# A change to a kernel

A Trainium2 kernel in raw Bass. Each change is traced through the code before it is run; then its result is given, and at the end why.

## The inputs

The reference program's inputs, by name, type and shape:

~~~text
L0_attn_x: float32 [2, 512, 256]
L0_attn_Wq: float32 [2048, 256]
L0_attn_Wk: float32 [2048, 256]
L0_attn_Wv: float32 [2048, 256]
L0_attn_Wo: float32 [256, 2048]
L0_ffn_router_w: float32 [32, 256]
L0_ffn_gate_w: float32 [32, 96, 256]
L0_ffn_up_w: float32 [32, 96, 256]
L0_ffn_down_w: float32 [32, 256, 96]
L1_attn_w_norm: float32 [256]
L1_attn_W_in: float32 [256, 1024]
L1_attn_conv_w: float32 [4, 512]
L1_attn_conv_b: float32 [512]
L1_attn_W_xp: float32 [512, 160]
L1_attn_W_dt: float32 [128, 512]
L1_attn_b_dt: float32 [512]
L1_attn_A_log: float32 [512, 16]
L1_attn_D: float32 [512]
L1_attn_W_out: float32 [512, 256]
L1_ffn_gate_cp: float32 [2033]
L1_ffn_up_cp: float32 [2033]
L1_ffn_down_cp: float32 [2033]
L2_attn_nu_log: float32 [32]
L2_attn_theta_log: float32 [32]
L2_attn_B_re: float32 [32, 256]
L2_attn_B_im: float32 [32, 256]
L2_attn_C_re: float32 [256, 32]
L2_attn_C_im: float32 [256, 32]
L2_attn_D: float32 [256]
L2_ffn_lut: float32 [16]
L2_ffn_gate_idx: int32 [688, 256]
L2_ffn_up_idx: int32 [688, 256]
L2_ffn_down_idx: int32 [256, 688]
L3_attn_w_q: float32 [256, 2048]
L3_attn_b_q: float32 [2048]
L3_attn_w_k: float32 [256, 2048]
L3_attn_b_k: float32 [2048]
L3_attn_w_v: float32 [256, 2048]
L3_attn_b_v: float32 [2048]
L3_attn_w_o: float32 [2048, 256]
L3_attn_b_o: float32 [256]
L3_ffn_router_scale: float32 [256]
L3_ffn_gate_w: float32 [256, 8]
L3_ffn_gate_up: float32 [8, 256, 512]
L3_ffn_down: float32 [8, 256, 256]
L3_ffn_per_expert_scale: float32 [8]
~~~

## The kernel

This version passes the check below. Parts that the changes do not touch are left out, as marked.

~~~python
from contextlib import ExitStack
import numpy as np
import concourse.bass as bass
from concourse import mybir
FP32 = mybir.dt.float32
FP32R = mybir.dt.float32r
BF16 = mybir.dt.bfloat16
INT32 = mybir.dt.int32
ACT = mybir.ActivationFunctionType
ALU = mybir.AluOpType
AXIS = mybir.AxisListType
P = 128
BATCH, T, D = 2, 512, 256
# ... lines 14 to 19 stand in the diff
E3, TOP3, I3 = 8, 2, 256
GROUPS = 8
F0 = E0 * I0 // GROUPS
F3 = E3 * I3 // GROUPS
CH, NS, RANK, TAPS = 512, 16, 128, 4
# ... lines 25 to 33 left out
LUT_COLS = KD * 2 * INTER2 + 6 * D
# ... lines 35 to 38 left out
        self.sem = ctx.enter_context(nc.semaphore(name))
        self.base = 0
    def at(self, n):
        return self.base + n
    def close(self, n):
        self.base = self.base + n
class Chain:
    def __init__(self, eng, count, start=0):
        self.eng, self.count, self.start, self.n = eng, count, start, 0
    def link(self, instruction):
        instruction.then_inc(self.count.sem, 1)
        self.n += 1
    def wait(self):
        self.eng.wait_ge(self.count.sem, self.count.at(self.start + self.n))
    def all(self, instruction):
        self.link(instruction)
        self.wait()
class Machine:
    def __init__(self, nc, ctx, dram):
        self.nc, self.ctx, self.dram = nc, ctx, dram
        self.signals = {}
        sb = lambda name, shape, dt=FP32: ctx.enter_context(nc.sbuf_tensor(name, shape, dt))
# ... lines 61 to 63 left out
        self.xnT_parts = [sb(f"xnT_{part}", [P, KD, T], FP32R) for part in ("high", "low")]
# ... lines 65 to 77 left out
        self.banks = ctx.enter_context(nc.psum_tensor("banks", [P, 6, 512], FP32))
    def sig(self, name):
        if name not in self.signals:
            self.signals[name] = Signal(self.nc, self.ctx, name)
        return self.signals[name]
# ... lines 83 to 90 left out
    def __init__(self, close=lambda: None, sync=None, tensor=None, vector=None, scalar=None, gpsimd=None):
        self.close, self.sync, self.tensor, self.vector, self.scalar, self.gpsimd = (
            close, sync, tensor, vector, scalar, gpsimd)
# ... lines 94 to 122 left out
def exact_product(nc, out, left, right, start, stop, **kw):
    for n, (a, b) in enumerate(((0, 0), (0, 1), (1, 0))):
        last = nc.tensor.matmul(out, left[a], right[b], start=start and n == 0, stop=stop and n == 2, **kw)
    return last
# ... lines 127 to 132 left out
def transition(m, ctx):
    nc, dram = m.nc, m.dram
    sb = m.local(ctx)
# ... lines 136 to 149 left out
    def load(sp):
        for b in range(BATCH):
            sp.dma_start(m.x_of[b][:], dram["x"][b].rearrange("(t p) d -> p t d", p=P))\
              .then_inc(m.sig(f"x_loaded{b}").sem, 16)
        for dst, src in constants:
            sp.dma_start(dst, src).then_inc(loaded.sem, 16)
# ... lines 156 to 162 left out
        chain = Chain(act, act_chain)
# ... lines 164 to 178 left out
        chain = Chain(dve, lru_chain)
# ... lines 180 to 204 left out
        chain = Chain(dve, lru_chain)
# ... lines 206 to 224 left out
    def close():
        for s, n in ((loaded, 16 * len(constants)), (lru_act, 3), (lru_dve, 3), (zeroed, 1)):
            s.close(n)
    return (Stage(sync=load, vector=zero, tensor=wait_constants), Stage(close, vector=vector, scalar=scalar),
            Stage(vector=powers))
class SplineRows:
    def __init__(self, m, ctx):
        sb = m.local(ctx)
        self.m = m
        self.rows = sb("spline_rows", [P, 8, 3, D])
        self.loaded, self.chain = m.sig("points_loaded"), m.sig("pool_chain")
# ... lines 236 to 240 left out
    def make(self, pool, interlude):
        m, nc = self.m, self.m.nc
        load = lambda n: pool.dma_start(self.coef[:, n % 2], m.dram["spline_coef"][n])\
            .then_inc(self.coef_loaded[n % 2].sem, 16)
        pool.dma_start(self.points[:], m.dram["spline_points"]).then_inc(self.loaded.sem, 16)
# ... lines 246 to 248 left out
        chain = Chain(pool, self.chain)
        for n in range(8):
            pool.wait_ge(self.coef_loaded[n % 2].sem, self.coef_loaded[n % 2].at(16 * (n // 2 + 1)))
            rows = self.rows[:, n]
            for j in range(WINDOW):
# ... lines 254 to 257 left out
                chain.wait()
# ... lines 259 to 262 left out
            chain.wait()
# ... lines 264 to 296 left out
        def close():
            turned.close(8)
            stored.close(8)
        return Stage(close, tensor=tensor, scalar=scalar)
class TableWeights:
# ... lines 302 to 304 left out
        sb = m.local(ctx)
# ... lines 306 to 312 left out
        self.loaded, self.chain = m.sig("table_loaded"), m.sig("table_chain")
        self.idx_loaded = [m.sig(f"idx_loaded{i}") for i in range(2)]
        self.read = m.sig("chunk_read")
    def load(self, sp, g, par):
        src = self.m.dram["lut_idx"][bass.ds(g, 1)].rearrange("a p f -> (a p) f")
        sp.dma_start(self.idx[:, par], src).then_inc(self.idx_loaded[par].sem, 16)
    def start(self, sp):
        sp.dma_start(self.table[:], self.m.dram["lut"].broadcast_to([P, LUT])).then_inc(self.loaded.sem, 16)
    def first(self, dve):
        dve.wait_ge(self.loaded.sem, self.loaded.at(16))
        low, high = (self.table[:].rearrange("p (j e) -> p e j", e=2)[:, e] for e in range(2))
        self.m.nc.vector.tensor_tensor(self.delta[:], high, low, ALU.subtract).then_inc(self.loaded.sem, 1)
    def part(self, dve, g, par, pair, quarter):
        nc, chain = self.m.nc, Chain(dve, self.chain, self.LINKS * g)
        carry = lambda n: nc.vector.memset(self.carrier[:, n:n + 1], 0.0)
        done = (0, 4, 4 + self.SPLIT, 8 + self.SPLIT)[quarter]
        chain.n = done
        tree, bits = self.leaves, self.bits
        if quarter == 0:
            dve.wait_ge(self.idx_loaded[par].sem, self.idx_loaded[par].at(16 * (pair + 1)))
# ... lines 333 to 335 left out
        if quarter == 1:
            chain.wait()
# ... lines 338 to 342 left out
        if quarter == 2:
            dve.wait_ge(self.leaves_ready.sem, self.leaves_ready.at(g + 1))
            chain.wait()
# ... lines 346 to 348 left out
        if quarter == 3:
            chain.wait()
# ... lines 351 to 353 left out
            chain.wait()
            carry(2)
            chain.link(nc.vector.copy_predicated(tree[:, 0], bits[:, 3], tree[:, 4]))
            chain.wait()
# ... lines 358 to 367 left out
    def close(self):
        self.bits_ready.close(GROUPS)
        self.leaves_ready.close(GROUPS)
        self.loaded.close(17)
        self.chain.close(GROUPS * self.LINKS)
        self.read.close(GROUPS)
        for s in self.idx_loaded:
            s.close(16 * GROUPS // 2)
# ... lines 376 to 382 left out
def normalise(m, b, layer, scalar_between=None, vector_between=None):
# ... lines 384 to 387 left out
    def vector(dve):
        chain = Chain(dve, ln_chain)
        if layer == 0:
            dve.wait_ge(m.sig(f"x_loaded{b}").sem, 16)
        if layer:
# ... lines 393 to 395 left out
            chain.wait()
        for t in range(NT):
            chain.link(nc.vector.bn_stats(m.stats[:, t], x[:, t]))
        chain.wait()
        for t in range(NT):
            chain.link(nc.vector.bn_aggr(m.mv[:, t], m.stats[:, t]))
        chain.wait()
# ... lines 403 to 412 left out
        for k in range(KD):
            dve.wait_ge(high_ready.sem, high_ready.at(k + 1))
            high, low = (part[:, k] for part in m.xnT_parts)
# ... lines 416 to 435 left out
    def close():
        for s, n in ((stepped, 1), (rooted, 1), (normed, NT), (turned, KD), (high_ready, KD), (low_ready, KD)):
            s.close(n)
    return Stage(close, vector=vector, scalar=scalar, tensor=tensor)
def wait_xnT(m, eng):
    for part in (m.sig("xnT_high"), m.sig("xnT_low")):
        eng.wait_ge(part.sem, part.at(KD))
SCORE_AT = {3: (0, 0), 2: (1, 0), 1: (2, 0), 0: (2, 2 * P)}
PROB_AT = {3: 0, 2: T, 1: T + 3 * P, 0: T + 5 * P}
PROB_COLS = 10 * P
TURNED_BANKS = ((0, 4 * P), (T, 3 * P), (T + 3 * P, 3 * P))
# ... lines 447 to 455 stand in the diff
    qk_ready, qk_rest_ready, max_ready = m.sig("qk_ready"), m.sig("qk_rest_ready"), m.sig("max_ready")
    exp_ready, probs_ready, v_ready = m.sig("exp_ready"), m.sig("probs_ready"), m.sig("v_ready")
    probsT_ready, y_ready, dve_chain = m.sig("probsT_ready"), m.sig("y_ready"), m.sig("dve_chain")
    rope_loaded = m.sig("rope_loaded")
# ... lines 460 to 478 stand in the diff
    yT, yT_low = sb("yT", [P, T], FP32R), sb("yT_low", [P, T], FP32R)
    row_max, neg_max = sb("row_max", [P, NT]), sb("neg_max", [P, NT])
    row_sum, row_inv = sb("row_sum", [P, NT]), sb("row_inv", [P, NT])
    if spline:
# ... lines 483 to 488 stand in the diff
    def prob_tile(i):
        return probs[:, PROB_AT[i]:PROB_AT[i] + (i + 1) * P]
    def turned_tile(k, of=None):
# ... lines 492 to 509 stand in the diff
        else:
            sp.dma_start(biases[:], m.dram["biases3"]).then_inc(rope_loaded.sem, 16)
            sp.dma_start(one_row[:], m.dram["ones"]).then_inc(rope_loaded.sem, 16)
            for half in range(2):
                sp.dma_start(bo_row[:, half, :], m.dram["bo"]).then_inc(rope_loaded.sem, 16)
# ... lines 515 to 534 stand in the diff
                for k in range(KD):
                    at = (which * KD + k) * HD
# ... lines 537 to 552 stand in the diff
                out = score_tile(i)
                q, key = slice(i * P, (i + 1) * P), slice(0, (i + 1) * P)
                if rotary:
                    nc.tensor.matmul(out, qkT[:, 0, q], qkT[:, 1, key], start=True, stop=False)
                else:
                    exact_product(nc, out, [a[:, 0, q] for a in (qkT, qkT_low)],
# ... lines 559 to 563 left out
        def turn():
            for k in range(NT):
                out = score_tile(3 - k)
                for i in range(k, NT):
                    last = nc.tensor.transpose(out[:, (i - k) * P:(i - k + 1) * P],
                                               prob_tile(i)[:, k * P:(k + 1) * P], m.ident[:])
                if k != 2:
                    last.then_inc(turned.sem, 1)
# ... lines 572 to 593 stand in the diff
            if not first:
                pe.wait_ge(probsT_ready.sem, probsT_ready.at(3 * h))
                if not rotary:
                    pe.wait_ge(probsT_low.sem, probsT_low.at(3 * h))
            score()
            if not final:
                project(h + 1, 1 - par)
# ... lines 601 to 623 stand in the diff
            clear_acc(m, pe)
        else:
            pe.wait_ge(rope_loaded.sem, rope_loaded.at(64))
            for h in range(2):
# ... lines 628 to 645 stand in the diff
                    last = nc.vector.scalar_tensor_tensor(
# ... lines 647 to 666 stand in the diff
                if n < 3:
                    dve.wait_ge(scored.sem, scored.at(3 * h + n + 1))
                chain.link(nc.vector.reduce_max(row_max[:, i:i + 1], score_tile(i), AXIS.X))
            chain.wait()
            nc.vector.tensor_scalar(neg_max[:], row_max[:], -QK_SCALE, None, ALU.mult)\
              .then_inc(max_ready.sem, 1)
            dve.wait_ge(exp_ready.sem, exp_ready.at(h + 1))
            chain.all(nc.vector.reciprocal(row_inv[:], row_sum[:]))
            for i in (3, 2, 1, 0):
                last = nc.vector.tensor_scalar(prob_tile(i), prob_tile(i), row_inv[:, i:i + 1], None,
                                               ALU.mult)
            last.then_inc(probs_ready.sem, 1)
        def store_low(h):
            if not rotary:
                for k, (at, cols) in enumerate(TURNED_BANKS):
                    dve.wait_ge(probsT_ready.sem, probsT_ready.at(3 * h + k + 1))
                    nc.vector.tensor_tensor(probsT_lows[:, at:at + cols], m.banks[:, k, 0:cols],
                                            probsT[:, at:at + cols].bitcast(FP32), ALU.subtract)\
                      .then_inc(probsT_low.sem, 1)
            dve.wait_ge(y_ready.sem, y_ready.at(h + 1))
            if rotary:
                last = nc.vector.scalar_tensor_tensor(yT_low[:], v_psum, 1.0 / 3.0, yT[:].bitcast(FP32),
                                                      ALU.mult, ALU.subtract)
            else:
                last = nc.vector.scalar_tensor_tensor(yT_low[:], v_psum, bias_of(h, 2), yT[:].bitcast(FP32),
# ... lines 692 to 728 stand in the diff
                last = nc.scalar.activation(prob_tile(i), score_tile(i), ACT.Exp, bias=neg_max[:, i:i + 1],
# ... lines 730 to 736 left out
        def store_y(h):
            act.wait_ge(attended.sem, attended.at(h + 1))
            if rotary:
                nc.scalar.activation(yT[:], v_psum, ACT.Copy, scale=1.0 / 3.0).then_inc(y_ready.sem, 1)
            else:
# ... lines 742 to 765 stand in the diff
        if ahead:
            ahead.second_high(act)
# ... lines 768 to 782 stand in the diff
                     (attended, HEADS), (added, HEADS + 1), (qk_ready, HEADS), (max_ready, HEADS), (exp_ready, HEADS),
# ... lines 784 to 791 stand in the diff
        else:
            rope_loaded.close(64)
            qk_high.close(2 * HEADS)
            v_low.close(HEADS)
# ... lines 796 to 801 stand in the diff
    return dram[bass.ds(h, 1)].rearrange("a p f -> (a p) f")
# ... lines 803 to 808 left out
        self.multiply, self.turn, self.add, self.activate = multiply, turn, add, activate
        self.store_turned, self.store_low, self.gate, self.close = store_turned, store_low, gate, close
        self.act_out, self.hidden = act_out, hidden
def gated_mlp_engines(m, shape, sb, first_bank, gate_up, down, scale_of, split, turned_banks=2):
# ... lines 813 to 815 left out
    F, R = shape.cols, len(shape.rows)
# ... lines 817 to 851 left out
    def turn(pe, n, par):
        pe.wait_ge(hidden_ready.sem, hidden_ready.at(n + 1))
        if turned_banks == 1 and n:
            pe.wait_ge(hiddenT_ready.sem, hiddenT_ready.at(n))
            pe.wait_ge(low_ready.sem, low_ready.at(n))
        for r, rows in enumerate(shape.rows):
            last = nc.tensor.transpose(turned_psum(par)[0:rows, r], hidden[par][:, r * P:r * P + rows], m.ident[:])
        last.then_inc(hidden_turned.sem, 1)
    def add(pe, n, t, par, gpar):
        pe.wait_ge(hiddenT_ready.sem, hiddenT_ready.at(n + 1))
        if split:
            pe.wait_ge(low_ready.sem, low_ready.at(n + 1))
            for r, rows in enumerate(shape.rows):
                left = [hiddenT[par][0:rows, r], hiddenT_low[par][0:rows, r]]
                last = exact_product(nc, m.acc_tile(t), left, [part[0:rows] for part in down(gpar, r)],
                                     False, False, skip_group_check=True)
# ... lines 868 to 879 left out
        last = nc.scalar.activation(hiddenT[par][:, 0:whole], turned_psum(par)[:, 0:whole], ACT.Copy)
# ... lines 881 to 884 left out
    def store_low(dve, n, par):
        dve.wait_ge(hiddenT_ready.sem, hiddenT_ready.at(n + 1))
        whole = sum(r == P for r in shape.rows)
        for rows, r in [(P, slice(0, whole))] + [(rows, slice(whole, R)) for rows in shape.rows[whole:]]:
            last = nc.vector.tensor_tensor(hiddenT_low[par][0:rows, r], turned_psum(par)[0:rows, r],
                                           hiddenT[par][0:rows, r].bitcast(FP32), ALU.subtract)
        last.then_inc(low_ready.sem, 1)
# ... lines 892 to 903 left out
    def close():
        n = NT * shape.groups
        for s in (gate_done, gated, hidden_ready, hidden_turned, hiddenT_ready, added):
            s.close(n)
        if split:
            low_ready.close(n)
# ... lines 910 to 912 left out
        self.load, self.route, self.begin_vector, self.choose = load, route, begin_vector, choose
        self.begin_scalar, self.first_high, self.second_high = begin_scalar, first_high, second_high
def mixture(m, layer, ctx, with_table=False, merged=True):
# ... lines 916 to 918 left out
    F, R = shape.cols, len(shape.rows)
# ... lines 920 to 926 left out
    dve_chain = m.sig("route_chain")
# ... lines 928 to 930 left out
    sb = m.local(ctx)
    GU = KD * 2 * F
    raw = [sb(f"experts{i}", [P, GU + R * D]) for i in range(2)]
    parts = [[sb(f"experts_{part}{i}", [P, GU + R * D], FP32R) for part in ("high", "low")] for i in range(2)]
# ... lines 935 to 949 left out
    multiply, turn, add = mlp.multiply, mlp.turn, mlp.add
    activate, store_turned, store_low, gate = mlp.activate, mlp.store_turned, mlp.store_low, mlp.gate
# ... lines 952 to 955 left out
    def load_router(sp):
        sp.dma_start(router[:], router_dram).then_inc(loaded.sem, 16)
        if layer == 3:
            sp.dma_start(router_scale[:], m.dram["router_scale"]).then_inc(loaded.sem, 16)
            sp.dma_start(per_expert[:], m.dram["per_expert"].broadcast_to([P, E])).then_inc(loaded.sem, 16)
    def sync(sp):
        def load(g, gpar):
            sp.dma_start(raw[gpar][:], head_rows(experts_dram, g)).then_inc(experts_loaded[gpar].sem, 16)
# ... lines 964 to 990 left out
    def tensor(pe):
# ... lines 992 to 994 left out
        def step(n, c, pair):
            if c < UNROLL:
                gpar, t, nxt = c // NT, c % NT, (c + 1) % UNROLL
            if n is not None and not (isinstance(n, int) and n == ITEMS - 1):
                if nxt % NT == 0:
                    pe.wait_ge(gu_split.sem, gu_split.at(2 * pair + (3 if nxt == 0 else 2)))
                multiply(nxt % NT, nxt % 2, nxt // NT)
            turn(pe, n, c % 2)
            if not (isinstance(n, int) and n == 0):
                prev = (c - 1) % UNROLL
                if prev % NT == 0:
                    pe.wait_ge(down_split.sem, down_split.at(2 * pair + 1 + prev // NT))
                add(pe, n - 1, prev % NT, prev % 2, prev // NT)
# ... lines 1008 to 1019 left out
        chain = Chain(dve, dve_chain)
# ... lines 1021 to 1035 left out
        chain = chains[0]
# ... lines 1037 to 1058 left out
        chain = chains[0]
# ... lines 1060 to 1076 left out
        def step(n, c, pair):
            nxt, nxt_pair = (c + 1) % UNROLL, pair + (c + 1) // UNROLL
            if not (isinstance(n, int) and n == ITEMS - 1):
                gate(dve, n + 1, 2 * nxt_pair + nxt // NT, nxt % NT, nxt % 2)
            store_low(dve, n, c % 2)
            if table:
                table.part(dve, 2 * pair + c // NT, c // NT, pair, c % NT)
# ... lines 1084 to 1115 left out
        def step_act(n, c, pair, final=False):
# ... lines 1117 to 1141 left out
        def low(columns, high, split, g, gpar):
            pool.wait_ge(high.sem, high.at(g + 1))
            nc.gpsimd.tensor_tensor(parts[gpar][1][:, columns], raw[gpar][:, columns],
                                    parts[gpar][0][:, columns].bitcast(FP32), ALU.subtract)\
              .then_inc(split.sem, 1)
# ... lines 1147 to 1165 left out
    def close():
        mlp.close()
        added.close(1)
        if table:
            table.close()
        loaded.close(16 * n_loads)
        for s in (routed, logits_in, exp_in):
            s.close(1)
        if layer == 3:
            stepped.close(1)
            rooted.close(1)
            scaled_router.close(1)
            square_step.close(NT)
        for s in experts_loaded:
            s.close(16 * GROUPS // 2)
        for s in (gu_high, gu_split, down_high, down_split):
            s.close(GROUPS)
# ... lines 1183 to 1185 left out
    nc, dram = m.nc, m.dram
# ... lines 1187 to 1199 left out
    dve_chain, rms_chain = m.sig("dve_chain"), m.sig("rms_chain")
# ... lines 1201 to 1208 left out
    sb = m.local(ctx)
# ... lines 1210 to 1217 left out
    split = sb("split", [3 * 2 * NS, T], BF16)
# ... lines 1219 to 1234 left out
    multiply, turn, add = mlp.multiply, mlp.turn, mlp.add
# ... lines 1236 to 1297 left out
        for which, stored, done in ((1, c_stored, c_spread), (0, b_stored, b_spread)):
# ... lines 1299 to 1313 left out
        for step in range(STEPS):
# ... lines 1315 to 1385 left out
        for step in range(STEPS):
# ... lines 1387 to 1397 left out
        chain = Chain(dve, rms_chain)
# ... lines 1399 to 1406 left out
        chain = Chain(dve, dve_chain)
# ... lines 1408 to 1458 left out
        for step in range(STEPS):
# ... lines 1460 to 1483 left out
        for step in range(STEPS):
# ... lines 1485 to 1488 left out
    def close():
        mlp.close()
        inflow_ready.close(KC * NS)
        for s, n in ((in_weights, 16), (loaded, 16 * len(loads)), (square_step, NT), (stepped, 1), (rooted, 1),
                     (scaled, NT), (turned, KD), (xmT_ready, KD), (projected, 2 * KC), (xs_ready, KC),
                     (z_ready, KC), (conv_ready, KC), (u_ready, KC), (low_rank, 1), (dt_in, 1), (bc_split, 1),
                     (b_spread, NS), (c_spread, NS), (first_tap, KC), (padded, 1), (b_stored, NS), (c_stored, NS), (dt_done, KC), (dt_parts, KC),
                     (softplus_step, 3), (delta_ready, 1), (decay_ready, KC * NS), (scanned, KC * NS + DECAYS),
                     (product_ready, KC * NS), (summed, KC * NS + PRODUCTS), (y_taken, KC), (gated_y, KC),
                     (joined, KC)):
            s.close(n)
# ... lines 1500 to 1504 left out
def linear_recurrence(m, b, ctx):
    nc, dram = m.nc, m.dram
# ... lines 1507 to 1511 left out
    sb = m.local(ctx)
    w_b, w_c = sb("w_b", [P, KD, N2]), sb("w_c", [N2, D])
    h = sb("h", [N2, T])
    GU = KD * 2 * INTER2
    pieces = [(0, GU // 2), (GU // 2, GU), (GU, LUT_COLS)]
    parts = [sb(f"lut_{part}", [P, LUT_COLS], FP32R) for part in ("high", "low")]
# ... lines 1518 to 1525 left out
    multiply, turn, add = mlp.multiply, mlp.turn, mlp.add
    activate, store_turned, gate = mlp.activate, mlp.store_turned, mlp.gate
    store_low = mlp.store_low
    lru_psum = m.banks[0:N2, 4 + 1, :]
    def sync(sp):
        sp.dma_start(w_b[:], dram["lru_b"]).then_inc(loaded.sem, 16)
        sp.dma_start(w_c[:], dram["lru_c"]).then_inc(loaded.sem, 16)
        sp.dma_start(skip[:], dram["lru_d"].broadcast_to([P, D])).then_inc(skip_loaded.sem, 16)
# ... lines 1534 to 1582 left out
    def scalar(act):
        def high(piece):
            at = slice(*pieces[piece])
            nc.scalar.activation(parts[0][:, at], m.lut_w[:, at], ACT.Copy).then_inc(piece_high.sem, 1)
# ... lines 1587 to 1594 left out
    def gpsimd(pool):
        for n, piece in enumerate((0, 2, 1)):
            at = slice(*pieces[piece])
            pool.wait_ge(piece_high.sem, piece_high.at(n + 1))
            nc.gpsimd.tensor_tensor(parts[1][:, at], m.lut_w[:, at], parts[0][:, at].bitcast(FP32),
                                    ALU.subtract).then_inc(piece_split.sem, 1)
# ... lines 1601 to 1606 left out
    def close():
        mlp.close()
        piece_high.close(3)
        piece_split.close(3)
        loaded.close(32)
        skip_loaded.close(16)
        skip_step.close(1)
        for s, n in ((projected, 1), (h_ready, STEPS + 1), (stepped, STEPS)):
            s.close(n)
# ... lines 1616 to 1632 left out
    def close():
        joined.close(2)
        stored.close(32)
    return Stage(close, sync=sync, tensor=tensor, vector=vector), Stage(sync=last_sync)
def attention_layer(m, b, layer, ctx, before=()):
    experts, ahead = mixture(m, layer, ctx)
    first, first_scalar, heads = attention(m, layer, ctx, ahead=ahead)
    norm = normalise(m, b, layer, first_scalar)
    run(m, first, *before, norm, heads, experts)
def hybrid_stack_kernel(nc, dram, out):
    with ExitStack() as ctx:
        m = Machine(nc, ctx, dram)
        before = []
        for b in range(BATCH):
            if b == 0:
                with ExitStack() as rows_ctx:
                    spline = SplineRows(m, rows_ctx)
                    constants, decay, powers = transition(m, rows_ctx)
                    with ExitStack() as layer_ctx:
                        first, first_scalar, heads = attention(m, 0, layer_ctx, spline)
# ... lines 1653 to 1671 left out
def shape_constants():
# ... lines 1673 to 1678 left out
    cos, sin = np.cos(theta.astype(np.float64)), np.sin(theta.astype(np.float64))
# ... lines 1680 to 1688 left out
    base, frac, at = spline_grid()
# ... lines 1690 to 1705 left out
    at = i - 1 - base[:, None]
    assert at.max() + 3 < WINDOW
    return base, frac, at
def spline_rows_of():
    half, q, p = np.meshgrid(np.arange(2), np.arange(4), np.arange(P), indexing="ij")
    return (4 * (half * P + p) + q).reshape(8, P)
def by_rows(w, rows=P):
    return np.ascontiguousarray(w.reshape(-1, rows, w.shape[-1]).transpose(1, 0, 2))
def laid_out(v):
    out = {"x": v["L0_attn_x"]}
    order = np.concatenate([np.arange(0, 32), np.arange(64, 96), np.arange(32, 64), np.arange(96, 128)])
# ... lines 1717 to 1726 stand in the diff
        both = np.stack([gate, up], 1).reshape(KD, P, 2, GROUPS, -1)
        return np.ascontiguousarray(both.transpose(3, 1, 0, 2, 4).reshape(GROUPS, P, -1))
    def down(w):
        w = w.reshape(GROUPS, -1, P, D)
        return np.ascontiguousarray(w.transpose(0, 2, 1, 3).reshape(GROUPS, P, -1))
    experts = lambda gate_up, down: np.ascontiguousarray(np.concatenate([gate_up, down], 2))
# ... lines 1733 to 1767 left out
def kernel(**inputs):
# ... lines 1769 to 1774 left out
    dram = {name[3:]: nc.dram_tensor(name, a.shape, mybir.dt.from_np(a.dtype), kind="ExternalInput").ap()
# ... lines 1776 to 1780 left out
~~~

## The check

Each version is built for the chip and then run in the instruction-level simulator with its race detector on. The run must end, and the outputs must be finite and agree with the reference within bounds. A version can fail by a data race, a semaphore race, a deadlock, NaN or inf, wrong values, a read of memory that it has not written, or a refusal by the build. The simulator fills memory that was never written with NaN and refuses most reads of bytes that still belong to an earlier tile.

## Change 1, to the kernel above

~~~diff
--- before.py
+++ after.py
@@ -14,6 +14,8 @@
 NT = T // P
 KD = D // P
 HEADS, HD = 16, 128
+PAIRS = HEADS // 2
+LOOP = 4
 QK_SCALE = float(HD) ** -0.5
 MASKED = -1e30
 E0, TOP0, I0 = 32, 4, 96
@@ -447,9 +449,12 @@
 def attention(m, layer, ctx, spline=None, ahead=None):
     nc = m.nc
     rotary = layer == 0
-    heads_dram = m.dram[f"heads{layer}"]
+    heads_dram, values_dram = m.dram[f"heads{layer}"], m.dram[f"values{layer}"]
     loaded = [m.sig(f"head_loaded{i}") for i in range(2)]
-    qkv_high, qkv_split, wo_high, wo_split = m.sig("qkv_high"), m.sig("qkv_split"), m.sig("wo_high"), m.sig("wo_split")
+    values_loaded = [m.sig(f"values_loaded{i}") for i in range(2)]
+    qk_split_high, qk_split, wo_high, wo_split = (m.sig("qk_weights_high"), m.sig("qk_weights_split"),
+                                                  m.sig("wo_high"), m.sig("wo_split"))
+    values_high, values_split = m.sig("values_high"), m.sig("values_split")
     qk_high, v_low, probsT_low, y_low = m.sig("qk_high"), m.sig("v_low"), m.sig("probsT_low"), m.sig("y_low")
     qk_projected, v_projected, scored = m.sig("qk_projected"), m.sig("v_projected"), m.sig("scored")
     turned, attended, added = m.sig("turned"), m.sig("attended"), m.sig("head_added")
@@ -460,19 +465,22 @@
     CHAIN_QK = 3 if rotary else 0
     CHAIN_SOFTMAX = 5
     sb = m.local(ctx)
-    QKV = 3 * KD * HD
-    raw = [sb(f"head{i}", [P, QKV + D]) for i in range(2)]
-    parts = [[sb(f"head_{part}{i}", [P, QKV + D], FP32R) for part in ("high", "low")] for i in range(2)]
+    QK = 2 * KD * HD
+    VALUES = KD * 2 * HD
+    raw = [sb(f"head{i}", [P, QK + D]) for i in range(2)]
+    raw_values = [sb(f"values{i}", [P, VALUES]) for i in range(2)]
+    parts = [[sb(f"head_{part}{i}", [P, QK + D], FP32R) for part in ("high", "low")] for i in range(2)]
+    values_parts = [[sb(f"values_{part}{i}", [P, VALUES], FP32R) for part in ("high", "low")] for i in range(2)]
     qkT = sb("qkT", [P, 2, T], FP32 if rotary else FP32R)
-    v = [sb(f"v{i}", [P, NT, HD], FP32 if rotary else FP32R) for i in range(2)]
+    v = [sb(f"v{i}", [P, NT, 2 * HD], FP32 if rotary else FP32R) for i in range(2)]
     if not rotary:
         qkT_low = sb("qkT_low", [P, 2, T], FP32R)
-        v_lows = [sb(f"v_low{i}", [P, NT, HD], FP32R) for i in range(2)]
+        v_lows = [sb(f"v_low{i}", [P, NT, 2 * HD], FP32R) for i in range(2)]
         probsT_lows = sb("probsT_low", [P, PROB_COLS], FP32R)
         biases = sb("biases", [P, HEADS, 3])
         bo_row, one_row = sb("bo_row", [1, 2, D]), sb("one_row", [1, P])
     if rotary:
-        rot = sb("rot", [64, 2, 2, T])
+        rot = sb("rot", [64, 2, T])
         rope_cos, rope_sin = sb("rope_cos", [64, T]), sb("rope_sin", [64, T])
     probs = sb("probs", [P, PROB_COLS])
     probsT = sb("probsT", [P, PROB_COLS], FP32 if rotary else FP32R)
@@ -483,6 +491,7 @@
         spline.allocate(sb)
     bias_of = lambda h, which: biases[:, bass.ds(h, 1), which:which + 1].rearrange("p a n -> p (a n)")
     qk_psum, v_psum = m.banks[:, 3:5, :], m.banks[:, 5, :]
+    halves_until = lambda h, c: h + 3 if not (isinstance(h, int) and h >= HEADS - 2) else HEADS
     def score_tile(i):
         b, at = SCORE_AT[i]
         return m.banks[:, b, at:at + (i + 1) * P]
@@ -492,18 +501,30 @@
         return (probsT if of is None else of)[:, PROB_AT[3 - k]:PROB_AT[3 - k] + (NT - k) * P]
     def load(sp, h, par):
         sp.dma_start(raw[par][:], head_rows(heads_dram, h)).then_inc(loaded[par].sem, 16)
-    def high_qkv(act, h, par, use):
+    def load_values(sp, pair, par):
+        sp.dma_start(raw_values[par][:], head_rows(values_dram, pair)).then_inc(values_loaded[par].sem, 16)
+    def high_qk(act, par, use):
         act.wait_ge(loaded[par].sem, loaded[par].at(16 * use))
-        nc.scalar.activation(parts[par][0][:, 0:QKV], raw[par][:, 0:QKV], ACT.Copy).then_inc(qkv_high.sem, 1)
-    def low(pool, columns, high, split, h, par):
-        pool.wait_ge(high.sem, high.at(h + 1))
-        nc.gpsimd.tensor_tensor(parts[par][1][:, columns], raw[par][:, columns],
-                                parts[par][0][:, columns].bitcast(FP32), ALU.subtract).then_inc(split.sem, 1)
-    low_qkv = lambda pool, h, par: low(pool, slice(0, QKV), qkv_high, qkv_split, h, par)
-    low_wo = lambda pool, h, par: low(pool, slice(QKV, QKV + D), wo_high, wo_split, h, par)
+        nc.scalar.activation(parts[par][0][:, 0:QK], raw[par][:, 0:QK], ACT.Copy).then_inc(qk_split_high.sem, 1)
+    def high_values(act, par, use):
+        act.wait_ge(values_loaded[par].sem, values_loaded[par].at(16 * use))
+        nc.scalar.activation(values_parts[par][0][:], raw_values[par][:], ACT.Copy).then_inc(values_high.sem, 1)
+    def low_qk(pool, h, par):
+        pool.wait_ge(qk_split_high.sem, qk_split_high.at(h + 1))
+        nc.gpsimd.tensor_tensor(parts[par][1][:, 0:QK], raw[par][:, 0:QK], parts[par][0][:, 0:QK].bitcast(FP32),
+                                ALU.subtract).then_inc(qk_split.sem, 1)
+    def low_wo(pool, h, par):
+        pool.wait_ge(wo_high.sem, wo_high.at(h + 1))
+        nc.gpsimd.tensor_tensor(parts[par][1][:, QK:], raw[par][:, QK:], parts[par][0][:, QK:].bitcast(FP32),
+                                ALU.subtract).then_inc(wo_split.sem, 1)
+    def low_values(pool, pair, par):
+        pool.wait_ge(values_high.sem, values_high.at(pair + 1))
+        nc.gpsimd.tensor_tensor(values_parts[par][1][:], raw_values[par][:], values_parts[par][0][:].bitcast(FP32),
+                                ALU.subtract).then_inc(values_split.sem, 1)
     def first_sync(sp):
-        load(sp, 0, 0)
-        load(sp, 1, 1)
+        for i in range(2):
+            load(sp, i, i)
+            load_values(sp, i, i)
         if rotary:
             sp.dma_start(rope_cos[:], m.dram["rope_cos"]).then_inc(rope_loaded.sem, 16)
             sp.dma_start(rope_sin[:], m.dram["rope_sin"]).then_inc(rope_loaded.sem, 16)
@@ -515,20 +536,30 @@
         if ahead:
             ahead.load(sp)
     def first_scalar(act):
-        high_qkv(act, 0, 0, 1)
-        nc.scalar.activation(parts[0][0][:, QKV:], raw[0][:, QKV:], ACT.Copy).then_inc(wo_high.sem, 1)
-        high_qkv(act, 1, 1, 1)
+        high_qk(act, 0, 1)
+        high_values(act, 0, 1)
+        nc.scalar.activation(parts[0][0][:, QK:], raw[0][:, QK:], ACT.Copy).then_inc(wo_high.sem, 1)
+        high_qk(act, 1, 1)
+        high_values(act, 1, 1)
     def first_gpsimd(pool):
-        low_qkv(pool, 0, 0)
+        low_qk(pool, 0, 0)
+        low_values(pool, 0, 0)
         low_wo(pool, 0, 0)
-        low_qkv(pool, 1, 1)
+        low_qk(pool, 1, 1)
+        low_values(pool, 1, 1)
     def sync(sp):
-        with sp.Fori(0, HEADS // 2 - 1) as i:
-            for par in range(2):
-                h = 2 * i + par
-                sp.wait_ge(qkv_split.sem, qkv_split.at(h + 1))
-                sp.wait_ge(wo_split.sem, wo_split.at(h + 1))
-                load(sp, h + 2, par)
+        def reload(h, c, pair):
+            sp.wait_ge(qk_split.sem, qk_split.at(h + 1))
+            sp.wait_ge(wo_split.sem, wo_split.at(h + 1))
+            load(sp, h + 2, c % 2)
+            if c % 2 == 0 and not (isinstance(pair, int) and pair + 2 >= PAIRS):
+                sp.wait_ge(values_split.sem, values_split.at(pair + 1))
+                load_values(sp, pair + 2, c // 2 % 2)
+        with sp.Fori(0, HEADS // LOOP - 1) as i:
+            for c in range(LOOP):
+                reload(LOOP * i + c, c, 2 * i + c // 2)
+        for h in range(HEADS - LOOP, HEADS - 2):
+            reload(h, h % LOOP, h // 2)
     def tensor(pe):
         def project_qk(par):
             for which in range(2):
@@ -537,16 +568,16 @@
                     last = exact_product(nc, qk_psum[:, which], [a[:, at:at + HD] for a in parts[par]],
                                          [a[:, k] for a in m.xnT_parts], k == 0, k == KD - 1)
             last.then_inc(qk_projected.sem, 1)
-        def project_v(par):
-            for t in range(NT):
+        def project_v(half, par):
+            for t in (2 * half, 2 * half + 1):
+                out = v_psum[:, (t % 2) * 2 * HD:(t % 2 + 1) * 2 * HD]
                 for k in range(KD):
-                    at = (2 * KD + k) * HD
-                    last = exact_product(nc, v_psum[:, t * P:(t + 1) * P],
-                                         [a[:, k, t * P:(t + 1) * P] for a in m.xnT_parts],
-                                         [a[:, at:at + HD] for a in parts[par]], k == 0, k == KD - 1)
+                    last = exact_product(nc, out, [a[:, k, t * P:(t + 1) * P] for a in m.xnT_parts],
+                                         [a[:, k * 2 * HD:(k + 1) * 2 * HD] for a in values_parts[par]],
+                                         k == 0, k == KD - 1)
             last.then_inc(v_projected.sem, 1)
         def project(h, par):
-            pe.wait_ge(qkv_split.sem, qkv_split.at(h + 1))
+            pe.wait_ge(qk_split.sem, qk_split.at(h + 1))
             project_qk(par)
         def score():
             for i in (3, 2, 1, 0):
@@ -572,22 +603,28 @@
         def add_head(par):
             for t in range(NT):
                 last = exact_product(nc, m.acc_tile(t), [a[:, t * P:(t + 1) * P] for a in (yT, yT_low)],
-                                     [a[:, QKV:] for a in parts[par]], False, False, skip_group_check=True)
+                                     [a[:, QK:] for a in parts[par]], False, False, skip_group_check=True)
             last.then_inc(added.sem, 1)
-        def attend(h, par):
+        def attend(h, c):
+            columns = slice(c % 2 * HD, (c % 2 + 1) * HD)
+            mine = v[c // 2 % 2]
             for k in range(NT):
                 if k < 3:
                     pe.wait_ge(probsT_ready.sem, probsT_ready.at(3 * h + k + 1))
                     if not rotary:
                         pe.wait_ge(probsT_low.sem, probsT_low.at(3 * h + k + 1))
                 if rotary:
-                    last = nc.tensor.matmul(v_psum[:, k * P:T], v[par][:, k], turned_tile(k),
+                    last = nc.tensor.matmul(v_psum[:, k * P:T], mine[:, k, columns], turned_tile(k),
                                             start=k == 0, stop=k == NT - 1)
                 else:
-                    last = exact_product(nc, v_psum[:, k * P:T], [v[par][:, k], v_lows[par][:, k]],
+                    last = exact_product(nc, v_psum[:, k * P:T],
+                                         [mine[:, k, columns], v_lows[c // 2 % 2][:, k, columns]],
                                          [turned_tile(k), turned_tile(k, probsT_lows)], k == 0, k == NT - 1)
             last.then_inc(attended.sem, 1)
-        def step(h, par, first=False, final=False):
+        def step(h, c, pair):
+            first, final = isinstance(h, int) and h == 0, isinstance(h, int) and h == HEADS - 1
+            with_values = not (isinstance(h, int) and h >= HEADS - 2)
+            par = c % 2
             pe.wait_ge(qk_ready.sem, qk_ready.at(h + 1))
             if rotary:
                 pe.wait_ge(qk_rest_ready.sem, qk_rest_ready.at(h + 1))
@@ -601,23 +638,24 @@
             elif ahead:
                 ahead.route(pe)
             if first:
-                pe.wait_ge(v_ready.sem, v_ready.at(1))
+                pe.wait_ge(v_ready.sem, v_ready.at(2))
                 if not rotary:
-                    pe.wait_ge(v_low.sem, v_low.at(1))
+                    pe.wait_ge(v_low.sem, v_low.at(2))
             else:
                 pe.wait_ge(y_ready.sem, y_ready.at(h))
                 pe.wait_ge(y_low.sem, y_low.at(h))
-            if not final:
-                project_v(1 - par)
-            pe.wait_ge(probs_ready.sem, probs_ready.at(h + 1))
-            turn()
+            if with_values:
+                pe.wait_ge(values_split.sem, values_split.at(pair + 2))
+                project_v(par, (c // 2 + 1) % 2)
             if not first:
                 pe.wait_ge(wo_split.sem, wo_split.at(h))
                 add_head(1 - par)
-            pe.wait_ge(v_ready.sem, v_ready.at(h + (1 if final else 2)))
+            pe.wait_ge(probs_ready.sem, probs_ready.at(h + 1))
+            turn()
+            pe.wait_ge(v_ready.sem, v_ready.at(halves_until(h, c)))
             if not rotary:
-                pe.wait_ge(v_low.sem, v_low.at(h + (1 if final else 2)))
-            attend(h, par)
+                pe.wait_ge(v_low.sem, v_low.at(halves_until(h, c)))
+            attend(h, c)
         pe.sem_inc(added.sem, 1)
         wait_xnT(m, pe)
         if rotary:
@@ -628,18 +666,24 @@
                 nc.tensor.matmul(m.acc[:, h, :], one_row[:], bo_row[:].rearrange("o a d -> o (a d)"), start=True,
                                  stop=False, skip_group_check=True)
         project(0, 0)
-        project_v(0)
-        step(0, 0, first=True)
-        with pe.Fori(0, HEADS // 2 - 1) as i:
-            step(2 * i + 1, 1)
-            step(2 * i + 2, 0)
-        step(HEADS - 1, 1, final=True)
+        pe.wait_ge(values_split.sem, values_split.at(1))
+        project_v(0, 0)
+        pe.wait_ge(v_ready.sem, v_ready.at(1))
+        if not rotary:
+            pe.wait_ge(v_low.sem, v_low.at(1))
+        project_v(1, 0)
+        step(0, 0, 0)
+        with pe.Fori(0, HEADS // LOOP - 1) as i:
+            for c in range(1, LOOP + 1):
+                step(LOOP * i + c, c % LOOP, 2 * i + c // 2)
+        for h in range(HEADS - LOOP + 1, HEADS):
+            step(h, h % LOOP, h // 2)
         pe.wait_ge(y_ready.sem, y_ready.at(HEADS))
         pe.wait_ge(y_low.sem, y_low.at(HEADS))
         pe.wait_ge(wo_split.sem, wo_split.at(HEADS))
         add_head(1)
     def vector(dve):
-        def spread_qk(h, par, at):
+        def spread_qk(h, at):
             if not rotary:
                 for which in range(2):
                     dve.wait_ge(qk_high.sem, qk_high.at(2 * h + which + 1))
@@ -647,20 +691,23 @@
                         qkT_low[:, which], qk_psum[:, which], bias_of(h, which),
                         qkT[:, which].bitcast(FP32), ALU.add, ALU.subtract)
                 last.then_inc(qk_ready.sem, 1)
-                dve.wait_ge(v_ready.sem, v_ready.at(h + 1))
-                flat = lambda a: a[:].rearrange("p t c -> p (t c)")
-                nc.vector.tensor_tensor(flat(v_lows[par]), v_psum, flat(v[par]).bitcast(FP32), ALU.subtract)\
-                  .then_inc(v_low.sem, 1)
                 return
             dve.wait_ge(qk_projected.sem, qk_projected.at(h + 1))
             chain = Chain(dve, dve_chain, at)
             sin = lambda a: rope_sin[a:a + 32].unsqueeze(1).broadcast_to([32, 2, T])
-            chain.link(nc.vector.tensor_tensor(rot[0:32, 0], qk_psum[32:64], sin(32), ALU.mult))
-            chain.link(nc.vector.tensor_tensor(rot[32:64, 0], qk_psum[0:32], sin(0), ALU.mult))
+            chain.link(nc.vector.tensor_tensor(rot[0:32], qk_psum[32:64], sin(32), ALU.mult))
+            chain.link(nc.vector.tensor_tensor(rot[32:64], qk_psum[0:32], sin(0), ALU.mult))
             cos = rope_cos[:].unsqueeze(1).broadcast_to([64, 2, T])
-            chain.link(nc.vector.tensor_tensor(rot[:, 1], qk_psum[0:64], cos, ALU.mult))
             chain.wait()
-            nc.vector.tensor_tensor(qkT[0:64], rot[:, 0], rot[:, 1], ALU.add).then_inc(qk_ready.sem, 1)
+            chain.link(nc.vector.tensor_tensor(qk_psum[0:64], qk_psum[0:64], cos, ALU.mult))
+            chain.wait()
+            nc.vector.tensor_tensor(qkT[0:64], rot[:], qk_psum[0:64], ALU.add).then_inc(qk_ready.sem, 1)
+        def spread_v(n, half, par):
+            if not rotary:
+                dve.wait_ge(v_ready.sem, v_ready.at(n + 1))
+                pair_of = lambda a: a[:, 2 * half:2 * half + 2].rearrange("p t c -> p (t c)")
+                nc.vector.tensor_tensor(pair_of(v_lows[par]), v_psum, pair_of(v[par]).bitcast(FP32), ALU.subtract)\
+                  .then_inc(v_low.sem, 1)
         def softmax(h, at):
             chain = Chain(dve, dve_chain, at)
             for n, i in enumerate((3, 2, 1, 0)):
@@ -692,37 +739,41 @@
                                                       ALU.add, ALU.subtract)
             last.then_inc(y_low.sem, 1)
         per = CHAIN_QK + CHAIN_SOFTMAX
+        def head(h, c):
+            at = CHAIN_QK + per * h
+            softmax(h, at)
+            spread_qk(h + 1, at + CHAIN_SOFTMAX)
+            if not (isinstance(h, int) and h >= HEADS - 2):
+                spread_v(h + 2, c % 2, (c // 2 + 1) % 2)
+            store_low(h)
         if ahead:
             ahead.begin_vector(dve)
         dve.wait_ge(rope_loaded.sem, rope_loaded.at(32 if rotary else 64))
-        spread_qk(0, 0, 0)
-        with dve.Fori(0, HEADS // 2 - 1) as i:
-            for par in range(2):
-                h = 2 * i + par
-                at = CHAIN_QK + per * h
-                softmax(h, at)
-                spread_qk(h + 1, 1 - par, at + CHAIN_SOFTMAX)
-                store_low(h)
-        softmax(HEADS - 2, CHAIN_QK + per * (HEADS - 2))
-        spread_qk(HEADS - 1, 1, CHAIN_QK + per * (HEADS - 2) + CHAIN_SOFTMAX)
-        store_low(HEADS - 2)
+        spread_qk(0, 0)
+        spread_v(0, 0, 0)
+        spread_v(1, 1, 0)
+        with dve.Fori(0, HEADS // LOOP - 1) as i:
+            for c in range(LOOP):
+                head(LOOP * i + c, c)
+        for h in range(HEADS - LOOP, HEADS - 1):
+            head(h, h % LOOP)
         softmax(HEADS - 1, CHAIN_QK + per * (HEADS - 1))
         if ahead:
             ahead.choose(dve)
         store_low(HEADS - 1)
     def scalar(act):
-        def spread_rest(h, par):
+        def spread_rest(h):
+            act.wait_ge(qk_projected.sem, qk_projected.at(h + 1))
             if rotary:
-                act.wait_ge(qk_projected.sem, qk_projected.at(h + 1))
                 nc.scalar.activation(qkT[64:P], qk_psum[64:P], ACT.Copy).then_inc(qk_rest_ready.sem, 1)
             else:
-                act.wait_ge(qk_projected.sem, qk_projected.at(h + 1))
                 for which in range(2):
                     nc.scalar.activation(qkT[:, which], qk_psum[:, which], ACT.Identity,
                                          bias=bias_of(h, which)).then_inc(qk_high.sem, 1)
-            act.wait_ge(v_projected.sem, v_projected.at(h + 1))
-            nc.scalar.activation(v[par][:].rearrange("p t c -> p (t c)"), v_psum, ACT.Copy)\
-              .then_inc(v_ready.sem, 1)
+        def store_v(n, half, par):
+            act.wait_ge(v_projected.sem, v_projected.at(n + 1))
+            out = v[par][:, 2 * half:2 * half + 2].rearrange("p t c -> p (t c)")
+            nc.scalar.activation(out, v_psum, ACT.Copy).then_inc(v_ready.sem, 1)
         def exponentials(h):
             act.wait_ge(max_ready.sem, max_ready.at(h + 1))
             for i in (3, 2, 1, 0):
@@ -742,24 +793,33 @@
                 nc.scalar.activation(yT[:], v_psum, ACT.Identity, bias=bias_of(h, 2)).then_inc(y_ready.sem, 1)
         def high_wo(h, par):
             act.wait_ge(added.sem, added.at(h))
-            nc.scalar.activation(parts[par][0][:, QKV:], raw[par][:, QKV:], ACT.Copy).then_inc(wo_high.sem, 1)
-        def head(h, par, use=None):
+            nc.scalar.activation(parts[par][0][:, QK:], raw[par][:, QK:], ACT.Copy).then_inc(wo_high.sem, 1)
+        def head(h, c, turn_of):
+            par = c % 2
+            last_heads = isinstance(h, int) and h >= HEADS - 2
             exponentials(h)
-            spread_rest(h + 1, 1 - par)
+            spread_rest(h + 1)
+            if not last_heads:
+                store_v(h + 2, par, (c // 2 + 1) % 2)
             store_turned(h)
-            if use is not None:
-                high_qkv(act, h + 2, par, use)
+            if not last_heads:
+                high_qk(act, par, 2 * turn_of + c // 2 + 2)
+                if par == 0 and not (isinstance(h, int) and h >= HEADS - 4):
+                    high_values(act, c // 2 % 2, turn_of + 2)
             store_y(h)
             high_wo(h + 1, 1 - par)
         if ahead:
             ahead.begin_scalar(act)
         if not rotary:
             act.wait_ge(rope_loaded.sem, rope_loaded.at(64))
-        spread_rest(0, 0)
-        with act.Fori(0, HEADS // 2 - 1) as i:
-            for par in range(2):
-                head(2 * i + par, par, i + 2)
-        head(HEADS - 2, 0)
+        spread_rest(0)
+        store_v(0, 0, 0)
+        store_v(1, 1, 0)
+        with act.Fori(0, HEADS // LOOP - 1) as i:
+            for c in range(LOOP):
+                head(LOOP * i + c, c, i)
+        for h in range(HEADS - LOOP, HEADS - 1):
+            head(h, h % LOOP, h // LOOP)
         if ahead:
             ahead.first_high(act)
         exponentials(HEADS - 1)
@@ -768,15 +828,19 @@
         store_turned(HEADS - 1)
         store_y(HEADS - 1)
     def gpsimd(pool):
-        def lows(h, par):
-            low_qkv(pool, h + 2, par)
-            low_wo(pool, h + 1, 1 - par)
+        def lows(h, c, pair):
+            low_qk(pool, h + 2, c % 2)
+            if c % 2 == 0 and not (isinstance(pair, int) and pair + 2 >= PAIRS):
+                low_values(pool, pair + 2, c // 2 % 2)
+            low_wo(pool, h + 1, 1 - c % 2)
         if spline:
-            spline.make(pool, lambda h: lows(h, h % 2) if h < HEADS - 2 else None)
+            spline.make(pool, lambda h: lows(h, h % LOOP, h // 2) if h < HEADS - 2 else None)
         else:
-            with pool.Fori(0, HEADS // 2 - 1) as i:
-                for par in range(2):
-                    lows(2 * i + par, par)
+            with pool.Fori(0, HEADS // LOOP - 1) as i:
+                for c in range(LOOP):
+                    lows(LOOP * i + c, c, 2 * i + c // 2)
+            for h in range(HEADS - LOOP, HEADS - 2):
+                lows(h, h % LOOP, h // 2)
         low_wo(pool, HEADS - 1, 1)
     def close():
         for s, n in ((qk_projected, HEADS), (v_projected, HEADS), (scored, 3 * HEADS), (turned, 3 * HEADS),
@@ -784,8 +848,10 @@
                      (probs_ready, HEADS), (v_ready, HEADS), (probsT_ready, 3 * HEADS), (y_ready, HEADS),
                      (dve_chain, HEADS * (CHAIN_QK + CHAIN_SOFTMAX))):
             s.close(n)
-        for s in (qkv_high, qkv_split, wo_high, wo_split, y_low):
+        for s in (qk_split_high, qk_split, wo_high, wo_split, y_low):
             s.close(HEADS)
+        for s in (values_high, values_split):
+            s.close(PAIRS)
         if rotary:
             qk_rest_ready.close(HEADS)
             rope_loaded.close(32)
@@ -796,6 +862,8 @@
             probsT_low.close(3 * HEADS)
         for s in loaded:
             s.close(16 * HEADS // 2)
+        for s in values_loaded:
+            s.close(16 * PAIRS // 2)
     return (Stage(sync=first_sync, gpsimd=first_gpsimd), first_scalar,
             Stage(close, sync, tensor, vector, scalar, gpsimd))
 def head_rows(dram, h):
@@ -1717,10 +1785,15 @@
     def heads(mats, wo):
         parts = [w.reshape(KD, P, HEADS, HD).transpose(2, 1, 0, 3).reshape(HEADS, P, KD * HD) for w in mats]
         return np.ascontiguousarray(np.concatenate(parts + [wo.reshape(HEADS, HD, D)], 2))
+    def values(w):
+        w = w.reshape(KD, P, PAIRS, 2 * HD).transpose(2, 1, 0, 3)
+        return np.ascontiguousarray(w.reshape(PAIRS, P, KD * 2 * HD))
     q, k, w = (v[f"L0_attn_W{c}"].T.reshape(D, HEADS, HD) for c in "qkv")
-    out["heads0"] = heads([q[..., order], k[..., order], w], v["L0_attn_Wo"].T)
+    out["heads0"] = heads([q[..., order], k[..., order]], v["L0_attn_Wo"].T)
+    out["values0"] = values(w)
     q, k, w = (v[f"L3_attn_w_{c}"].reshape(D, HEADS, HD) for c in "qkv")
-    out["heads3"] = heads([q, k, w], v["L3_attn_w_o"])
+    out["heads3"] = heads([q, k], v["L3_attn_w_o"])
+    out["values3"] = values(w)
     out["biases3"] = np.ascontiguousarray(np.stack([v[f"L3_attn_b_{c}"].reshape(HEADS, HD).T for c in "qkv"], 2))
     out["bo"] = v["L3_attn_b_o"].reshape(1, D)
     def gate_up(gate, up):
~~~

### Trace

1. Hunks in order.
- Constants `PAIRS = 8`, `LOOP = 4`.
- Signals: `qkv_*` become `qk_weights_*`. New are `values_loaded0/1`, `values_high`, `values_split`.
- Buffers: `raw`/`parts` go from 1024 to 768 columns. `raw_values`/`values_parts` (512 columns) are new. `v`/`v_lows` double, `rot` halves.
- Helpers: `halves_until`, `load_values`, `high_values`, `low_values`, and first stages that prepare pairs 0 and 1.
- Sync, PE, DVE, ACT and Pool loops: three trips of four heads, with the rest unrolled.
- PE: `project_v` makes two t-tiles of 256 columns in bank 5. `add_head` moves ahead of `turn`.
- DVE: the cosine product is written in place in banks 3 and 4. `spread_v` is split out.
- ACT: `store_v` is split out.
- `close` counts, and host layout `values0`/`values3`.

2. Host layout. `w` is (256, 16, 128). `w.reshape(KD, P, PAIRS, 2 * HD).transpose(2, 1, 0, 3)` gives (8, 128, 2, 256), flattened to 512 columns, which is `VALUES`. PE reads `a[:, k * 2 * HD:(k + 1) * 2 * HD]`, the same order. `heads` concatenates 256 + 256 + 256 = 768 = `QK + D`, and `wo` starts at `QK` = 512. Names and widths agree.

3. Do the loops cover every head once? PE runs `step(0, 0, 0)`. Then i=0 gives h=1..4 with `pair = 2*i + c//2` = 0,1,1,2 and `c % LOOP` = 1,2,3,0. Trip i=2 ends at h=12, and the static tail covers 13, 14, 15. DVE and ACT loop over 0..11, then 12..14, then handle 15 apart. Sync and Pool do 0..11, then 12 and 13, so the last load is head 15. Covered.

4. Projections of values: which pair and half? At h=0 `project_v(par, (c // 2 + 1) % 2)` is half 0 from buffer 1, after `values_split.at(2)`: pair 1. At h=6 (c=2, pair 3), half 0 from buffer 0 after `at(5)`: pair 4, which lives in buffer 0. At h=13 (c=1, pair 6), half 1 from buffer 1 after `at(8)`: pair 7. Total increments of `v_projected` are 2 + 14 = 16, matching `(v_projected, HEADS)`. ACT's `store_v(h + 2, par, (c // 2 + 1) % 2)` also fires for h ≤ 13, as does DVE's `spread_v`. All three counts come to 16.

5. Can bank 5 be overwritten while still read? The first half is followed by `v_ready.at(1)` and, without rotary, `v_low.at(1)` before the second. Step 0 waits `at(2)` before its own projection. Later steps wait `y_ready.at(h)` and `y_low.at(h)`, so both readers of the previous attend result are done. Before `attend`, `halves_until` gives h+3: 3 at h=0, 16 at h=13, then 16 at 14 and 15. That is exactly what has been stored. Within one half, the second tile's `start` clears the bank's bits, as the PSUM page of the Trainium skill states for `first_mm`. The first tile's sum is already complete, and cleared bits leave its data intact.

6. Is a `v` buffer overwritten under a reader? At h=2 pair 2 goes into `v[0]`, last read by `attend(1)`. `store_v(4)` waits `v_projected.at(5)`, issued after PE met `y_ready.at(2)`, which follows `attended` of head 1. Writes of `v_lows` follow through `v_ready`. While h=2 runs, attend reads `v[1]`, the other buffer. The column slice `c % 2 * HD` picks the head within the pair, and row order (t, 256) matches `out = v_psum[:, (t % 2) * 2 * HD:...]`.

7. Weight buffers. `high_values(act, c // 2 % 2, turn_of + 2)` at h=0 writes buffer 0 for pair 2, after `store_v(2)` waited `v_projected.at(3)`. Pair 0's projections are the first two, so the readers have finished. At h=10, turn 2, buffer 1, use 4: pair 9//2... the pair there is 5, so pair 7 is loaded, the fourth use of buffer 1. Right. At h=12 the guard `h >= HEADS - 4` skips. Sync and Pool skip by `pair + 2 >= PAIRS` with 8 ≥ 8. Counts: `values_high` and `values_split` 2 + 6 = 8 = `PAIRS`; each `values_loaded` gets 4 × 16 = 64 = `16 * PAIRS // 2`. `raw_values` is reloaded after `values_split.at(pair + 1)`, and Pool's read comes after ACT's. Each semaphore has one load in flight at a time.

8. QK weights: `2 * turn_of + c // 2 + 2` is 2 at h=0, 6 at h=9 (turn 2, c=1) and 8 at h=13. Head 15 is the eighth use of buffer 1. The overwrite follows `spread_rest(h + 1)`, which waited `qk_projected.at(h + 2)`, so head h's projection had read them.

9. Does the new order deadlock? Take a middle step h=6. PE: score, project 7, `y_ready.at(6)`, `values_split.at(5)`, add head 5, `probs_ready`, turn, `v_ready.at(9)`, attend.
Values 5 come from Pool's lows at h=4, fed by ACT head 4, which is past. `wo_split.at(6)` comes from ACT head 4's `high_wo(5)`, gated by `added.at(5)`: the initial increment plus adds 0..3, the last in step 4. Met.
ACT head 6: exponentials, `spread_rest(7)`, `store_v(8)`, `store_turned`. PE reaches `project_v` without needing any of the later ones.
DVE softmax 6 gives `probs_ready`; then `spread_qk(7)`, `spread_v(8)`, store_low. `spread_v` needs only `store_v(8)`, and PE waits on it only after turn. No cycle. Pool's order (qk, values, wo) equals ACT's.
Layer 0 at `b == 0` takes its `lows` from `spline.make`; the lines that call the interlude are left out.

10. Moved `add_head`: it reads `yT`, after `y_ready.at(h)` and `y_low.at(h)`, both still above it. `store_y(h)` rewrites `yT` after `attended.at(h + 1)`, later on PE; matmuls complete in program order by the TensorE page. Ordered.

11. In-place cosine. Could it overwrite `qk_psum[0:64]` while the sine products still read it? Both are linked and `chain.wait()` stands before the write. The sum then waits for the third link. Three links equal `CHAIN_QK = 3`. Each instruction has one PSUM input and an fp32 output, both legal. ACT reads partitions 64..127 of the same banks at that time: other quadrants, which the PSUM page measured clean. PE rewrites the bank in `project(h + 1)` only after `qk_ready.at(h + 1)` and `qk_rest_ready`, beginning with `start`. `rot` is rewritten after the next `qk_projected`, which follows that `qk_ready`.

12. Space. Weights grow by 1536 columns, 6144 bytes; `v` by 4096, offset in the rotary layer by `rot` at −4096. The rotary layer grows by 6 KiB, layer 3 by 14 KiB with `v_lows`. The mixture of layer 3 is about 18 KiB smaller in expert weights than layer 0's (1536 against 2304 columns, six buffers), which offsets its larger attention. Many allocations are left out, so no total can be formed. Four more semaphores are added; the total is likewise unseen.

13. Weighing. No fault was found. The riskiest new access is the DVE write into `qk_psum[0:64]`, closed by the `chain.wait()` before it and by PE's wait on `qk_ready.at(h + 1)`. What remains is the unseen SBUF total. A pass is to be expected, with a build refusal for space as the leading alternative.

Verdict before the run: it passes the check (chance of passing: 80 in 100).

### Result

The version passed the check. It also gave the right result on a Trainium2 chip.

## Why change 1 passed

A near version failed with a data race:

~~~text
RaceCondition: Single-core race (core 0)
WRITE(banks) without proper synchronization with prior op READ(banks) which is DVE instruction #42, but this WRITE is only synchronized with DVE instructions through #40.
Prior Instruction I-872 : DVE TensorTensor wait:S[qk_projected]>=1 out=[dt.float32@rot_3_set:[[1024, 32], [1, 1024]]] in=[dt.float32@banks_set+99840:[[3072, 32], [1, 1024]], dt.float32@rope_sin_3_set+16384:[[512, 32], [0, 2], [1, 512]]] op=AluOpType.mult  update:S[dve_chain]++1
[cut]
~~~

From that version to this one:

~~~diff
--- before.py
+++ after.py
@@ -699,4 +699,5 @@
             chain.link(nc.vector.tensor_tensor(rot[32:64], qk_psum[0:32], sin(0), ALU.mult))
             cos = rope_cos[:].unsqueeze(1).broadcast_to([64, 2, T])
+            chain.wait()
             chain.link(nc.vector.tensor_tensor(qk_psum[0:64], qk_psum[0:64], cos, ALU.mult))
             chain.wait()
~~~

The easiest place to break is the in-place cosine product. The kernel before change 1 wrote it to `rot[:, 1]`; here it overwrites `qk_psum[0:64]`, which both sine products read: `qk_psum[32:64]` for `rot[0:32]` and `qk_psum[0:32]` for `rot[32:64]`.

The `chain.wait()` before that write makes the DVE wait until both linked reads have counted. A second wait then holds the sum that reads the result. PE rewrites the banks only after `qk_ready.at(h + 1)` and `qk_rest_ready`; the scalar engine's copy covers only partitions 64 and up.

The near version lacks that first wait and differs in nothing else. Its message names DVE instruction #42 (I-872), the first sine product: start 99840 is 32 * 3072 + 3 * 512, partition 32 of bank 3. `qk_projected` >= 1 places it at head 0. The report is cut before the writer; likely it is the cosine product, synchronized with DVE only through #40.

The deciding rule, that issue order on the DVE does not order a later write behind an earlier read, comes from the message. The Trainium skill's VectorE page measures a same-engine read-after-write as unsafe, not this write-after-read. The near version on a chip: not run.

The trace in hindsight. The forecast was right. Step 11 decided it: it asked whether the cosine write could overtake the sine reads and closed that with the right line. Step 7 has one false fragment, "pair 9//2...": at h=10 the pair is 10//2 = 5, as the step then says. The other recounted numbers hold, among them 16 value halves, 8 splits, three links per head, and growth of 6 KiB and 14 KiB.

Step 9 left the layer 0 interlude call in `spline.make` open, and step 12 left the SBUF and semaphore totals open, all on left-out lines. The pass settles that this build fits and that the run ends.

To carry over. When a scratch result is moved in place onto a PSUM operand, check that every earlier read of those bytes is waited for before the write, even when reader and writer are on the same VectorE queue.
